# A change to a kernel

A Trainium2 kernel in Tile. Each change is traced through the code before it is run; then its result is given, and at the end why.

## The inputs

From the reference program:

~~~python
kernel_name = 'mk_gnn_resnorm_d1_gnn_r8_8e77fd'
~~~

The reference program's inputs, by name, type and shape:

~~~text
x: float32 [12500, 128]
src: int32 [412500]
dst: int32 [412500]
edge_attr_64: float32 [412500, 64]
L0_gnn_Wn: float32 [128, 128]
L0_gnn_bn: float32 [128]
L0_gnn_Wq: float32 [128, 128]
L0_gnn_bq: float32 [128]
L0_gnn_Wk: float32 [128, 128]
L0_gnn_bk: float32 [128]
L0_gnn_Wv: float32 [128, 128]
L0_gnn_bv: float32 [128]
L0_gnn_We: float32 [64, 128]
L0_gnn_be: float32 [128]
L0_gnn_A1: float32 [384, 128]
L0_gnn_b1: float32 [128]
L0_gnn_A2: float32 [128, 8]
L0_gnn_b2: float32 [8]
L0_gnn_gamma: float32 [128]
L0_gnn_beta: float32 [128]
~~~

## The kernel

This version passes the check below. Parts that the changes do not touch are left out, as marked.

~~~python
from contextlib import ExitStack
import numpy as np
import concourse.bass as bass
import concourse.tile as tile
from concourse import bass_isa, mybir
from concourse._compat import with_exitstack
from concourse.masks import make_identity
FP = mybir.dt.float32
BF = mybir.dt.bfloat16
I32 = mybir.dt.int32
U8 = mybir.dt.uint8
AF = mybir.ActivationFunctionType
ALU = mybir.AluOpType
AX = mybir.AxisListType
PSUM = bass.MemoryType.PSUM
DRAM = bass.MemoryType.DRAM
P = 128
D = 128
DE = 64
H = 8
EPS = 1e-5
SLOPE = 0.2
NB = 7
GT = 8
CG = 4
BLKS = 6
XA = 3
SPAN = 42
NP = 6
CUTS = 0, 0.1266, 0.2804, 0.4615, 0.6427, 0.8238, 1
TABS = 2
WIDTH = 14
HOLD = 7
LATE = 3
R = 4
WR = 260
CH = 52
FIRST = 39
# ... lines 39 to 43 left out
        def means(g0, g1):
            return [
                (min(e, g1 * GT * P) - g0 * GT * P) * max(0, -(-(n - b) // nb)) / n
                for b in range(nb)
            ]
        self.tiles = [
            max(-(-int(np.ceil(m + 4.4 * m**0.5)) // P) for m in means(*part))
            for part in self.parts
        ]
# ... lines 53 to 65 left out
    def bounds(self):
        out = []
        first = np.arange(self.nb + 1) * self.cap
        for p in range(NP):
            lo = first + np.array(self.lo[p] + [0]) if p < TABS else first
            end = first + np.array([self.tiles[p] * P] * self.nb + [self.trash])
            out.append(np.stack([first, lo, end]))
        return np.array(out, np.float32)
def general(
    ctx, tc, n_edges, x, xT, src, dst, ea, pack, rows_b, A2, b2, gamma, beta, out,
):
# ... lines 77 to 79 left out
    T = src.shape[1]
    G = T // GT
    HALF = GT * P // 2
    const = ctx.enter_context(tc.tile_pool(name="gconst", bufs=1))
    dram = ctx.enter_context(tc.tile_pool(name="gdram", bufs=1, space=DRAM))
    tq = dram.tile([rows, D], FP, name="tq")
    tk = dram.tile([rows, D], FP, name="tk")
    tv = dram.tile([rows, D], FP, name="tv")
    acc = [dram.tile([rows + P, D], FP, name=f"acc{r}") for r in range(R)]
    srcI = const.tile([P, T], I32)
    nc.sync.dma_start(out=srcI, in_=src)
    nc.vector.tensor_scalar(srcI, srcI, rows - 1, None, op0=ALU.min)
    dstI = const.tile([P, T], I32)
    nc.sync.dma_start(out=dstI, in_=dst)
    ident = const.tile([P, P], FP)
    make_identity(nc, ident)
    below = const.tile([P, P], FP)
# ... lines 97 to 101 left out
    spare = const.tile([P, 1], FP)
    nc.gpsimd.iota(spare, pattern=[[0, 1]], base=rows, channel_multiplier=1,
                   allow_small_or_imprecise_dtypes=True)
    eps = const.tile([P, 1], FP)
    nc.vector.memset(eps, EPS)
    def row_bcast(ap, n, name):
        t = const.tile([P, n], FP, name=name)
        nc.scalar.dma_start(out=t, in_=ap.to_broadcast([P, n]))
        return t
# ... lines 111 to 113 left out
    A2s = const.tile([D, H], FP)
    nc.scalar.dma_start(out=A2s, in_=A2)
    We2 = const.tile([P, 2, D], FP)
    with tc.tile_pool(name="gprep", bufs=1) as prep, tc.tile_pool(
        name="gnodes", bufs=3
    ) as nodes, tc.tile_pool(name="gpprep", bufs=1, space=PSUM) as pprep, tc.tile_pool(
        name="gpnode", bufs=4, space=PSUM
    ) as pnode:
        zero = prep.tile([P, (nb + 1) * D], FP)
# ... lines 123 to 130 left out
        banks = [pprep.tile([P, 2 * D], FP, name=name) for name in ("pw", "pe", "pb")]
# ... lines 132 to 136 left out
        for g in range(nb // NB):
            xt = nodes.tile([D, NB, P], FP)
            nc.sync.dma_start(out=xt, in_=xT[:, g * NB : (g + 1) * NB, :])
            ns = nodes.tile([P, 4, NB, D], FP)
            for j in range(NB):
                pn = pnode.tile([P, 4 * D], FP)
# ... lines 143 to 153 left out
    srcF = const.tile([P, T], FP)
    nc.vector.tensor_copy(srcF, srcI)
    toSpare = const.tile([P, T], FP)
    nc.vector.tensor_scalar(toSpare, srcF, -1.0, spare, op0=ALU.mult, op1=ALU.add)
    def gather(to, table, idx, t):
        nc.gpsimd.indirect_dma_start(
            out=to, out_offset=None, in_=table[:, :],
            in_offset=bass.IndirectOffsetOnAxis(ap=idx[:, t : t + 1], axis=0),
        )
    S = const.tile([P, T], FP)
    with tc.tile_pool(name="gea", bufs=3) as eap, tc.tile_pool(
        name="ggath", bufs=3
    ) as gp, tc.tile_pool(name="ghid", bufs=4) as hp, tc.tile_pool(
        name="gph", bufs=5, space=PSUM
    ) as php, tc.tile_pool(name="gpsc", bufs=2, space=PSUM) as pscp:
        for c0 in range(0, G, CG):
            ng = min(CG, G - c0)
            nt = ng * GT
            eat = eap.tile([P, CG, HALF], FP)
            nc.sync.dma_start(out=eat[:, :ng, :], in_=ea[:, c0 : c0 + ng, :])
            psc = pscp.tile([P, CG * GT, H], FP)
            for gi in range(ng):
                t0 = (c0 + gi) * GT
                qg = gp.tile([P, GT, D], FP)
                kg = gp.tile([P, GT, D], FP)
# ... lines 179 to 181 left out
                for h in range(2):
                    ph = php.tile([D, HALF], FP)
# ... lines 184 to 190 left out
                    low = hp.tile([D, HALF], FP)
                    nc.scalar.activation(low, ph, AF.Copy, scale=SLOPE)
                    hm = hp.tile([D, HALF], FP)
# ... lines 194 to 199 left out
            z = hp.tile([P, CG * GT, H], FP)
# ... lines 201 to 204 left out
            zl = hp.tile([P, CG * GT, H], FP)
# ... lines 206 to 217 left out
    mx = const.tile([P, 1], FP)
    nc.vector.tensor_reduce(mx, S, AX.X, ALU.max)
    mxa = const.tile([P, 1], FP)
    nc.gpsimd.partition_all_reduce(mxa, mx, P, bass_isa.ReduceOp.max)
    nmx = const.tile([P, 1], FP)
    nc.vector.tensor_scalar(nmx, mxa, -1.0 / H, None, op0=ALU.mult)
    sm = const.tile([P, 1], FP)
    nc.scalar.activation(S, S, AF.Exp, bias=nmx, scale=1.0 / H, accum_out=sm)
    sma = const.tile([P, 1], FP)
    nc.gpsimd.partition_all_reduce(sma, sm, P, bass_isa.ReduceOp.add)
    rs = const.tile([P, 1], FP)
    nc.vector.reciprocal(rs, sma)
    nc.vector.tensor_scalar(S, S, rs, None, op0=ALU.mult)
    with tc.tile_pool(name="gvg", bufs=3) as vp, tc.tile_pool(
        name="gsel", bufs=2 * GT + 2
    ) as sp, tc.tile_pool(name="gscr", bufs=2) as scrp, tc.tile_pool(
        name="gidx", bufs=3
    ) as ip, tc.tile_pool(name="gso", bufs=3) as op_, tc.tile_pool(
        name="gpT", bufs=4, space=PSUM
    ) as pTp, tc.tile_pool(name="gpo", bufs=4, space=PSUM) as pop:
        def front(g):
            vg = vp.tile([P, GT, D], FP)
            for i in range(GT):
                gather(vg[:, i, :], tv, dstI, g * GT + i)
            cnt = ip.tile([P, GT], FP)
            sels = []
            for q in range(GT // 4):
                pT = pTp.tile([P, 4, P], FP)
# ... lines 246 to 250 left out
                for i in range(4):
                    j = q * 4 + i
                    t = g * GT + j
                    sel = sp.tile([P, P], FP)
# ... lines 255 to 258 left out
                    scr = scrp.tile([P, P], FP)
# ... lines 260 to 265 left out
            mv = ip.tile([P, GT], FP)
            nc.vector.scalar_tensor_tensor(
                mv, cnt, 1.0, toSpare[:, cols], op0=ALU.min, op1=ALU.mult
            )
            idx = ip.tile([P, GT], I32)
            nc.vector.tensor_tensor(idx, mv, srcF[:, cols], op=ALU.add)
            return vg, sels, idx
        def back(g, vg, sels, idx):
            so = op_.tile([P, GT, D], FP)
            for q in range(GT // 4):
                po = pop.tile([P, 4, D], FP)
# ... lines 277 to 294 left out
    with tc.tile_pool(name="gfin", bufs=2) as fp, tc.tile_pool(name="gst", bufs=4) as stp:
        for g in range(nb // NB):
            bl = slice(g * NB, (g + 1) * NB)
            xs = fp.tile([P, NB, D], FP)
            nc.scalar.dma_start(out=xs, in_=x[:, bl, :])
            parts = fp.tile([P, R, NB, D], FP)
            for r in range(R):
                nc.sync.dma_start(
                    out=parts[:, r, :, :],
                    in_=acc[r][:rows, :].rearrange("(p b) d -> p b d", p=P)[:, bl, :],
                )
            y = fp.tile([P, NB, D], FP)
            nc.vector.tensor_add(y, parts[:, 0, :, :], parts[:, 1, :, :])
            y2 = fp.tile([P, NB, D], FP)
            nc.gpsimd.tensor_add(y2, parts[:, 2, :, :], parts[:, 3, :, :])
            nc.vector.tensor_add(y, y, y2)
            two_norms(nc, fp, stp, y, xs, gamma_b, beta_b, eps, out[:, bl, :])
def load_weights(nc, prep, pack, rows_b):
    pk = prep.tile([D, pack.shape[1] + 2 * D], FP, name="pk")
    bias = prep.tile([P, 5, D], FP, name="bias")
    cut = 7 * D
    nc.sync.dma_start(out=pk[:, 2 * D : 2 * D + cut], in_=pack[:, :cut])
    nc.scalar.dma_start(
        out=bias[:, 2:5, :].rearrange("p s d -> p (s d)"), in_=rows_b.to_broadcast([P, 3 * D])
    )
    nc.scalar.dma_start(out=pk[:, 2 * D + cut :], in_=pack[:, cut:])
    nc.vector.memset(bias[:, 1, :], 0.0)
    return pk, bias
def first_layer(nc, banks, pk, bias):
    W = pk[:, : 4 * D].rearrange("k (s d) -> k s d", s=4)
# ... lines 325 to 341 left out
def two_norms(nc, fp, stp, y, xs, gamma_b, beta_b, eps, out, norms=None):
    def stats(y):
        mv = stp.tile([P, NB, 2], FP)
        for j in range(NB):
            st = stp.tile([P, 6], FP)
            nc.vector.bn_stats(st, y[:, j, :])
            nc.vector.bn_aggr(mv[:, j, :], st)
        sd = stp.tile([P, NB], FP)
        nc.scalar.activation(sd, mv[:, :, 1], AF.Sqrt, bias=eps)
        rstd = stp.tile([P, NB], FP)
        nc.vector.reciprocal(rstd, sd)
        return mv, rstd
    def normed(to, y, mv, rstd):
        if norms is not None:
            off = stp.tile([P, NB], FP)
            nc.vector.scalar_tensor_tensor(
                off, mv[:, :, 0], -1.0, rstd, op0=ALU.mult, op1=ALU.mult
            )
            for j in range(NB):
# ... lines 361 to 365 left out
        for j in range(NB):
            nc.vector.tensor_scalar(
                to[:, j, :], y[:, j, :], mv[:, j, 0:1], rstd[:, j : j + 1],
                op0=ALU.subtract, op1=ALU.mult,
            )
    def wide(b):
        return b.rearrange("p (o d) -> p o d", o=1).to_broadcast([P, NB, D])
    n1 = fp.tile([P, NB, D], FP)
# ... lines 374 to 377 left out
    o = fp.tile([P, NB, D], FP)
# ... lines 379 to 383 left out
):
    nc = tc.nc
    nb = plan.nb
    T = src.shape[1]
    G = T // GT
    NBK = nb + 1
    EG = GT * P
    const = ctx.enter_context(tc.tile_pool(name="const", bufs=1))
    dram = ctx.enter_context(tc.tile_pool(name="dram", bufs=1, space=DRAM))
    qtab = dram.tile([P, nb, 3 * D], BF, name="qtab")
    kvtab = dram.tile([nb * P, 6 * D], BF, name="kvtab")
    htab = dram.tile([P, nb, D], FP, name="htab")
    xtab = dram.tile([P, nb, D], FP, name="xtab")
    atab = [dram.tile([P, nb, D], FP, name=f"atab{p}") for p in range(NP)]
    rtab = [dram.tile([plan.rows, WR], FP, name=f"rtab{k}") for k in range(TABS)]
    dtab = dram.tile([G, EG], U8, name="dtab")
    stab = dram.tile([G, 1], I32, name="stab")
    ident = const.tile([P, P], FP)
    make_identity(nc, ident)
    identB = const.tile([P, P], BF)
    nc.vector.tensor_copy(identB, ident)
    iotaE = const.tile([P, P, 4], BF)
    nc.gpsimd.iota(iotaE, pattern=[[1, P], [0, 4]], base=0, channel_multiplier=0,
                   allow_small_or_imprecise_dtypes=True)
    iotaP = const.tile([P, 1], FP)
    nc.gpsimd.iota(iotaP, pattern=[[0, 1]], base=0, channel_multiplier=1,
                   allow_small_or_imprecise_dtypes=True)
    eps = const.tile([P, 1], FP)
# ... lines 412 to 416 left out
    zeros = dram.tile([P, fmax, WR], FP, name="zeros")
    empty = None
    def empties(pool):
        nonlocal empty
        empty = pool.tile([P, fmax, WR], FP, name="empty")
        nc.gpsimd.memset(empty, 0.0)
        nc.sync.dma_start(out=zeros, in_=empty)
    def fill(k, n):
        b, top = 0, plan.tiles[k]
        while b < nb:
            m = 1
            while m < n and b + m < nb and plan.fill[k][b + m] == plan.fill[k][b]:
                m += 1
            a = plan.cap // P - plan.fill[k][b]
            if a < top:
                yield b, m, a, top - a
            b += m
    def fill_top(k, n):
        top, most = plan.tiles[k], plan.cap // P
        if top < most:
            for b in range(0, nb, n):
                yield b, min(n, nb - b), top, most - top
# ... lines 439 to 451 left out
    WeS = const.tile([P, D], FP)
    TM = max(min(2, WIDTH // t) * t for t in plan.tiles)
    work = ctx.enter_context(ExitStack())
    pool = lambda name, bufs, **k: work.enter_context(tc.tile_pool(name=name, bufs=bufs, **k))
    hp = pool("hid", 2)
    wts = hp.tile([D, TM * P], FP, name="hm")
# ... lines 458 to 461 left out
    def kv_rows(c):
        return kvtab[c * NB * P : (c + 1) * NB * P, :].rearrange("(p b) w -> p (b w)", p=P)
# ... lines 464 to 483 left out
    pscp = pool("psc", 1, space=PSUM)
    psmp = pool("psm", 2, space=PSUM)
    tab_pool = ctx.enter_context(ExitStack())
    xp, np_, tmp = (
        tab_pool.enter_context(tc.tile_pool(name=name, bufs=bufs))
        for name, bufs in (("xq", 2), ("nq", 1), ("eq", 1))
    )
    bad = const.tile([P, 4 + 2 * NP], FP)
    nc.vector.memset(bad, -1.0)
    blk = const.tile([P, T], BF)
    srcl = const.tile([P, T], U8)
    twin = const.tile([P, T], U8)
    start = const.tile([1, G], I32)
    chunks = [(0, min(FIRST, G))] + [(g, min(g + CH, G)) for g in range(FIRST, G, CH)]
    mm = const.tile([P, 2, len(chunks)], FP)
    nc.vector.memset(mm, 0.0)
    def edges(tmp, c, size):
# ... lines 501 to 503 left out
        if c:
            dI = tmp.tile([size, EG], I32, name="dI")
            nc.sync.dma_start(out=dI[:m, :], in_=dst_g[g0:g1, :])
            sI = tmp.tile([P, size * GT], I32, name="sI")
# ... lines 508 to 511 left out
        first = tmp.tile([size, 1], FP, name="first")
# ... lines 513 to 516 left out
        db = tmp.tile([size, EG], U8, name="db")
        nc.vector.tensor_scalar(db[:m, :], dI[:m, :], first[:m, :], None, op0=ALU.subtract)
        dl = tmp.tile([size, EG], BF, name="dl")
        nc.vector.tensor_scalar(dl[:m, :], dI[:m, :], first[:m, :], None, op0=ALU.subtract)
        row = tmp.tile([size, 1], I32, name="row")
# ... lines 522 to 530 left out
        q = tmp.tile([P, size * GT], FP, name="q")
        qm, sm = q[:, : m * GT], sI[:, : m * GT]
        nc.vector.tensor_scalar(
            qm, sm, 1.0 / nb, 0.5 / nb - 0.5, op0=ALU.mult, op1=ALU.add
        )
        nc.vector.tensor_scalar(qm, qm, 1.5 * 2.0**23, None, op0=ALU.add)
# ... lines 537 to 539 left out
        pad = tmp.tile([P, size * GT], FP, name="pad")
        nc.vector.tensor_scalar(
            pad[:, : m * GT], sm, nb * P - 0.5, float(nb), op0=ALU.is_gt, op1=ALU.mult
        )
        yield
        nc.vector.scalar_tensor_tensor(qm, qm, -float(nb), sm, op0=ALU.mult, op1=ALU.add)
        bf = blk[:, ts]
        nc.vector.tensor_add(bf, qm, pad[:, : m * GT])
        bg = bf.rearrange("p (g t) -> p g t", t=GT)
        tw = tmp.tile([P, size * GT], BF, name="tw")
        nc.vector.memset(tw, 0.0)
        tg = tw[:, : m * GT].rearrange("p (g t) -> p g t", t=GT)
        for d in range(1, GT):
            if d % 2:
                yield
            same = tmp.tile([P, size, GT], BF, name="same")
# ... lines 556 to 560 left out
    dI0 = tmp.tile([CH, EG], I32, name="dI")
    sI0 = tmp.tile([P, CH * GT], I32, name="sI")
    def load_first():
        m = chunks[0][1]
        nc.sync.dma_start(out=dI0[:m, :], in_=dst_g[:m, :])
        nc.sync.dma_start(out=xt0, in_=xN[:, 0, :, :])
        nc.sync.dma_start(out=sI0[:, : m * GT], in_=src[:, : m * GT])
    xt0 = xp.tile([D, NB, P], FP, name="xt")
    with tc.tile_pool(name="prep", bufs=1) as prep:
        bank = psmp.tile([P, 4 * P], FP, name="psm")
        banks = bank[:, : 2 * D], bank[:, 2 * D :], pscp.tile([P, 4 * P], FP, name="psc")
# ... lines 572 to 574 left out
        nodes = [
            php.tile([P, 4 * P], FP, name="ph"), php.tile([P, 4 * P], FP, name="ph"),
            psmp.tile([P, 4 * P], FP, name="psm"),
            pkvp.tile([P, 2, 2, 2 * D], FP, name="pkv").rearrange("p h i w -> p (h i w)"),
        ]
        sp = np_.tile([P, NB, 3, 2, D], BF, name="sp1")
# ... lines 581 to 601 left out
        for to, of in ((Wkv, W[:, 1:3, :]), (bias_kv, bias[:, 1:3, :]), (WeS, We_)):
            nc.vector.tensor_copy(to, of)
        for to, of in ((Wqh, W[:, 0:4:3, :]), (bias_qh, bias[:, 0:4:3, :])):
# ... lines 605 to 608 left out
    A2s = const.tile([D, 32], FP)
    b2_c = const.tile([P, 1], FP)
    headsum = const.tile([P, 4], FP)
    def heads_consts():
        nc.vector.memset(A2s, 0.0)
        nc.sync.dma_start(out=A2s[:, :H], in_=A2)
        nc.vector.memset(b2_c, 0.0)
        nc.vector.memset(headsum, 0.0)
        for j in range(4):
            nc.sync.dma_start(out=b2_c[32 * j : 32 * j + H, :], in_=b2)
            nc.vector.memset(headsum[32 * j : 32 * j + 32, j : j + 1], 1.0)
    def spans():
        lim = const.tile([P, 2], FP)
        for i, (op, most) in enumerate(((ALU.max, SPAN - 1.0), (ALU.min, 0.0))):
            nc.vector.tensor_reduce(lim[:, i : i + 1], mm[:, i, :], AX.X, op)
            sign = 1.0 if op == ALU.max else -1.0
            nc.vector.tensor_scalar(
                bad[:, i : i + 1], lim[:, i : i + 1], sign, -sign * most, op0=ALU.mult, op1=ALU.add
            )
    node = const.tile([P, 1], FP)
# ... lines 629 to 631 left out
    spare = const.tile([P, 1], FP)
# ... lines 633 to 636 left out
    above = const.tile([P, P], BF)
# ... lines 638 to 642 left out
    rest = const.tile([P, P], BF)
# ... lines 644 to 650 left out
    for t in sorted(set(plan.tiles)):
        placed[t] = const.tile([P, t], FP, name=f"placed{t}")
        nc.gpsimd.iota(placed[t], pattern=[[1, t]], base=-t * P, channel_multiplier=t,
                       allow_small_or_imprecise_dtypes=True)
    def begin(p):
        pcs[p] = pcp.tile([P, 4 * P], FP, name="pc")[:, :NBK]
        nc.tensor.matmul(
            pcs[p], ident[0:NP, p : p + 1].to_broadcast([NP, P]), firsts[0], start=True,
            stop=False, skip_group_check=True,
        )
    def make(p):
        g0, g1 = plan.parts[p]
        def load(g):
            if g >= G:
                return
            if g % 2 == 0:
                m = min(2, G - g)
                eat = eap.tile([P, 2, EG // 2], FP)
                nc.sync.dma_start(out=eat[:, :m, :], in_=ea[:, g : g + m, :])
                dstb = eap.tile([P, 2, EG], U8)
# ... lines 671 to 682 left out
            kvs = kvp.tile([P, 2 * D], BF)
# ... lines 684 to 691 left out
        def onehots(g):
            if g >= G:
                return
            oh = lp.tile([P, 2, NBK, 4], BF)
# ... lines 696 to 703 left out
            four = one.tile([P, NBK, 4], BF, name="four")
            nc.vector.tensor_add(four, oh[:, 0, :, :], oh[:, 1, :, :])
            few[g] = lp.tile([P, NBK, 2], BF, name="few")
            nc.vector.tensor_add(few[g], four[:, :, :2], four[:, :, 2:])
            ohd = wp.tile([P, EG], BF)
            nc.vector.tensor_scalar(ohd, data[g][1], node, None, op0=ALU.is_equal)
            ohds[g], ohs[g] = ohd, oh
        def count(g, m):
            for i in range(GT // 4):
                nc.tensor.matmul(
                    pcs[p + (g >= g1)], m, few[g][:, :, i], start=False, stop=False, skip_group_check=True
                )
        def before(g):
            if g >= G:
                return
            if g == g1:
                ended()
                begin(p + 1)
            elif p == 0 and g == plan.gate:
                gated()
            count(g, above)
        def masked(g):
            if g >= G:
                return
            ats[g] = one.tile([P, GT, NBK], FP, name="ats")
            nc.vector.tensor_tensor(
                ats[g].rearrange("p (h t) b -> p h t b", h=2),
                pcs[p + (g >= g1)].rearrange("p (o q b) -> p o q b", o=1, q=1)
                .to_broadcast([P, 2, 4, NBK]),
                ohs.pop(g).rearrange("p h b t -> p h t b"), op=ALU.mult,
            )
        def places(g):
            if g >= G:
                return
            pos = lp.tile([P, GT], FP)
            nc.vector.tensor_reduce(pos, ats.pop(g), AX.X, ALU.add)
            idx = ixp.tile([P, GT], I32)
            nc.vector.scalar_tensor_tensor(
                idx, pos, float(plan.rows - GT), twin[:, g * GT : (g + 1) * GT],
                op0=ALU.min, op1=ALU.add,
            )
            idxs[g] = idx
        def after(g):
            if g < G:
                count(g, rest)
                few.pop(g)
        def rows(g, j):
            (eat, _, kvs), ohd = data[g], ohds[g]
            pk = pkvp.tile([P, 2, 2, 2 * D], FP, name="pkv")
# ... lines 753 to 767 left out
        def evacuate(g, j, pk):
            rec = rp.tile([P, 2, 2, WR], FP)
# ... lines 770 to 790 left out
        def limits():
            lims[p] = [one.tile([P, NBK], FP, name=name) for name in ("low", "high")]
            for i, lim in enumerate(lims[p]):
                nc.sync.dma_start(
                    out=lim, in_=bounds[p, i + 1 : i + 2, :].to_broadcast([P, NBK])
                )
        def worst(a, b, to, c):
            nc.vector.tensor_tensor(to, a, b, op=ALU.subtract)
            nc.vector.tensor_reduce(bad[:, c : c + 1], to, AX.X, ALU.max)
        def gated():
            runf = one.tile([P, NBK], FP, name="run")
            nc.vector.tensor_copy(runf, pcs[p])
            worst(runf, lims[p][0], runf, 3 + 2 * NP)
        def ended():
            runf = one.tile([P, NBK], FP, name="run")
# ... lines 806 to 810 left out
            masks[p] = maskp.tile([P, nb * max(plan.tiles)], BF, name="mask")
# ... lines 812 to 817 left out
        if p == 0:
            firsts.append(const.tile([NP, NBK], FP, name="firsts"))
# ... lines 820 to 857 left out
    NU = len(units)
    ref = const.tile([P, NU + 1], FP)
    nc.gpsimd.memset(ref, 3e38)
    sums = const.tile([P, NU], FP)
    nc.gpsimd.memset(sums, 0.0)
    refs = const.tile([P, nb], FP)
    last = [NU]
    state = {}
    def sums_of(bp):
# ... lines 867 to 890 left out
        def do(step, fn, *args, late=0):
            steps.setdefault(max(step, 0), []).append((late, fn, args))
        def load(i):
            p, bs, t = units[i]
            cap, n, m = plan.cap, plans[i][0], len(bs)
            rt = bp.tile([P, TM, WR], FP, name="rt")
            nc.sync.dma_start(
                out=rt[:, :n, :].rearrange("p (u t) w -> p u (t w)", u=m),
                in_=rtab[p % TABS][bs[0] * cap : (bs[0] + m) * cap, :]
                .rearrange("(u c) w -> u c w", u=m)[:, : t * P, :]
                .rearrange("u (p t) w -> p u (t w)", p=P),
            )
            state[i] = dict(rt=rt, hm={}, oh={}, sel={})
        def load_q(i):
            bs = units[i][1]
            qs = qp.tile([P, 2, 3, D], BF, name="qs")
            nc.sync.dma_start(
                out=qs[:, : len(bs), :, :].rearrange("p b s d -> p b (s d)"),
                in_=qtab[:, bs[0] : bs[-1] + 1, :],
            )
            state[i]["qs"] = qs
        def sources(i):
            st, nt = state[i], plans[i][0]
            st["sl"] = slp.tile([P, TM], BF, name="sl")
            p, bs, t = units[i]
            nc.vector.scalar_tensor_tensor(
                st["sl"][:, :nt], masks[p][:, bs[0] * t : (bs[-1] + 1) * t], -1e30,
                st["rt"][:, :nt, 2 * D], op0=ALU.mult, op1=ALU.add,
            )
        def turn(i):
            st, nt = state[i], plans[i][0]
            st["pT"] = pscp.tile([P, 4 * P], FP, name="psc")
            nc.tensor.matmul(
                st["pT"][:nt, :P], st["sl"][:, :nt], identB, start=True, stop=True
            )
        def turned(i):
            st, nt = state[i], plans[i][0]
            st["slT"] = scp.tile([TM, P], U8, name="slT")
            nc.vector.tensor_scalar(
                st["slT"][:nt, :], st.pop("pT")[:nt, :P], 0.0, None, op0=ALU.max
            )
        def put(i):
            st, nt = state[i], plans[i][0]
            st["row"] = srow.tile([TM, P], U8, name="row")
            nc.sync.dma_start(out=st["row"][:nt, :], in_=st.pop("slT")[:nt, :])
        def spread(i):
            st, nt = state[i], plans[i][0]
            st["rowB"] = rowp.tile([P, TM * P], U8, name="rowB")
            nc.sync.dma_start(
                out=st["rowB"][:, : nt * P],
                in_=st.pop("row")[:nt, :].rearrange("t e -> (t e)")[None, :]
                .to_broadcast([P, nt * P]),
            )
        def onehot(i, t0, n, k):
            st = state[i]
            st["oh"][k] = op_.tile([P, 4 * P], BF, name="ohT")
            nc.vector.tensor_scalar(
                st["oh"][k][:, : n * P], st["rowB"][:, t0 * P : (t0 + n) * P], iotaP, None,
                op0=ALU.is_equal,
            )
        def hidden(i, t0, c, n, k):
            st = state[i]
            oh = st["oh"].pop(k)
            ph = php.tile([D, 4 * P], FP, name="ph")
# ... lines 955 to 969 left out
            if c == 0:
                st["hm"][t0 - c] = hp.tile([D, TM * P], FP, name="hm")
            st["ph", k] = ph
        def sloped(i, t0, c, n, k):
            hm = state[i]["hm"][t0 - c][:, c * P : (c + n) * P]
            nc.scalar.activation(hm, state[i]["ph", k][:, : n * P], AF.Copy, scale=SLOPE)
        def leaky(i, t0, c, n, k):
            hm, ph = state[i]["hm"][t0 - c][:, c * P : (c + n) * P], state[i].pop(("ph", k))
            nc.vector.tensor_tensor(hm, ph[:, : n * P], hm, op=ALU.max)
        def slices(m):
            sw = -(-m // 4)
            return sw, [(j, min(sw, m - j)) for j in range(0, m, sw)]
        def scores(i, t0, m):
# ... lines 983 to 985 left out
            psc = pscp.tile([P, 4 * P], FP, name="psc")
# ... lines 987 to 993 left out
                (32 * q, 32 * q + 32, n) for q, (_, n) in enumerate(sl) if q >= full
            ]
        def biased(i):
            st = state[i]
            psc, pieces = st["z"]
            z = zp_.tile([P, 4 * P], FP, name="z")
            st["z"] = z, pieces
            for p0, p1, n in pieces:
                nc.scalar.activation(
                    z[p0:p1, : n * P], psc[p0:p1, : n * P], AF.Identity, bias=b2_c[p0:p1, :]
                )
        def leaky_scores(i):
            z, pieces = state[i]["z"]
            for p0, p1, n in pieces:
                zs = z[p0:p1, : n * P]
                nc.vector.scalar_tensor_tensor(zs, zs, SLOPE, zs, op0=ALU.mult, op1=ALU.max)
        def heads(i, t0, m):
            st = state[i]
            sw, sl = slices(m)
            if t0 == 0:
                st["psS"] = psmp.tile([P, 4 * P], FP, name="psm")
            z = st.pop("z")[0]
            for j in range(sw):
                nv = sum(n > j for _, n in sl)
                nc.tensor.matmul(
                    st["psS"][:, t0 + j : t0 + j + (nv - 1) * sw + 1 : sw],
                    z[: 32 * nv, j * P : (j + 1) * P], headsum[: 32 * nv, :nv],
                    start=True, stop=True,
                )
        def maxima(i):
            st, nt = state[i], plans[i][0]
            st["S"] = scp.tile([P, TM], FP, name="S")
            nc.vector.scalar_tensor_tensor(
                st["S"][:, :nt], st["sl"][:, :nt], 0.0, st["psS"][:, :nt],
                op0=ALU.min, op1=ALU.add,
            )
            st["mx"] = scp.tile([P, 1], FP, name="mx")
            nc.vector.tensor_reduce(st["mx"], st["S"][:, :nt], AX.X, ALU.max)
        def maximum(i):
            st = state[i]
            psS = st["psS"]
            nc.tensor.matmul(
                psS[:, :P], st.pop("mx").to_broadcast([P, P]), ident, start=True, stop=True
            )
        def reference(i):
            st, u = state[i], i
            psS = st["psS"]
            m1 = scp.tile([P, 1], FP, name="m1")
            nc.vector.tensor_reduce(m1, psS[:, :P], AX.X, ALU.max)
            nc.vector.scalar_tensor_tensor(
                ref[:, u : u + 1], m1, -1.0 / H, ref[:, last[0] : last[0] + 1],
                op0=ALU.mult, op1=ALU.min,
            )
            last[0] = u
        def weights(i):
            st, nt, u = state[i], plans[i][0], i
            st["w"] = scp.tile([P, TM], FP, name="w")
            nc.scalar.activation(
                st["w"][:, :nt], st.pop("S")[:, :nt], AF.Exp, bias=ref[:, u : u + 1],
                scale=1.0 / H, accum_out=sums[:, u : u + 1],
            )
        def select(i, t0, n):
            st = state[i]
            ohs = selp.tile([P, P, 4], BF, name="ohs")
            nc.vector.tensor_tensor(
                ohs[:, :, :n], iotaE[:, :, :n],
                st["sl"][:, t0 : t0 + n].rearrange("p (o t) -> p o t", o=1)
                .to_broadcast([P, P, n]),
                op=ALU.is_equal,
            )
            st["sel"][t0] = ohs
        def weigh(i, t0, n):
            st = state[i]
            ohs = st["sel"].pop(t0)
            ohw = selp.tile([P, 4, P], FP, name="ohw")
            for j in range(n):
                nc.scalar.activation(
                    ohw[:, j, :], ohs[:, :, j], AF.Copy, scale=st["w"][:, t0 + j : t0 + j + 1]
                )
            st["sel"][t0] = ohw
        def before_it(i):
            p, bs, _ = units[i]
            if p:
                old = oldp.tile([P, 2, D], FP, name="old")
                nc.sync.dma_start(out=old[:, : len(bs), :], in_=atab[p - 1][:, bs[0] : bs[-1] + 1, :])
                state[i]["old"] = old
        def lowered(i):
            p, bs, _ = units[i]
            here, m = refs[:, bs[0] : bs[-1] + 1], len(bs)
            if p:
                state[i]["by"] = scp.tile([P, 2], FP, name="by")
                nc.scalar.activation(
                    state[i]["by"][:, :m], here, AF.Exp, bias=ref[:, i : i + 1], scale=-1.0
                )
            nc.scalar.activation(here, ref[:, i : i + 1].to_broadcast([P, m]), AF.Copy)
        def add(i, t0, n):
            st, t = state[i], units[i][2]
            ohw = st["sel"].pop(t0)
            for j in range(n):
                u, k = divmod(t0 + j, t)
                nc.tensor.matmul(
                    st["psS"][:, (1 + u) * P : (2 + u) * P], ohw[:, j, :],
                    st["rt"][:, t0 + j, D : 2 * D], start=(k == 0), stop=(k == t - 1),
                )
        def total(i):
            st, (p, bs, _) = state[i], units[i]
            m, psS = len(bs), st.pop("psS")
            st["part"] = scp.tile([P, 2, D], FP, name="part")
            if p == 0:
                nc.vector.tensor_copy(
                    st["part"][:, :m, :].rearrange("p u d -> p (u d)"), psS[:, P : (1 + m) * P]
                )
                return
            old, by = st.pop("old"), st.pop("by")
            for u in range(m):
                nc.vector.scalar_tensor_tensor(
                    st["part"][:, u, :], old[:, u, :], by[:, u : u + 1],
                    psS[:, (1 + u) * P : (2 + u) * P], op0=ALU.mult, op1=ALU.add,
                )
        def store(i):
            p, bs, _ = units[i]
            nc.sync.dma_start(
                out=atab[p][:, bs[0] : bs[-1] + 1, :], in_=state.pop(i)["part"][:, : len(bs), :]
            )
        for i, (nt, nk, s0, load_at, f, e, turn_at) in enumerate(plans):
            do(load_at, load, i)
            do(s0 - turn_at - 2 - e, sources, i)
            do(s0 - turn_at, turn, i)
            do(s0 - turn_at + 1 + e, turned, i)
            do(s0 - turn_at + 1 + e, put, i)
            do(s0 - turn_at + 3 + 2 * e, spread, i)
            do(s0 - 9, load_q, i)
            for k in range(nk):
                c = 4 * k
                n, s = min(4, nt - c), s0 + 2 * k
                do(s - 1 - e, onehot, i, c, n, k)
                do(s, hidden, i, c, c, n, k)
                do(s + 1, sloped, i, c, c, n, k, late=1)
                do(s + 2, leaky, i, c, c, n, k, late=1)
            z = s0 + 2 * nk + 1
            do(z, scores, i, 0, nt)
            do(z + 1 + e, biased, i)
            do(z + 2 + e, leaky_scores, i)
            do(z + 3 + 2 * e, heads, i, 0, nt)
            do(f, maxima, i)
            do(f + 1, maximum, i, late=1)
            do(f + 2 + e, reference, i)
            do(f + 3 + e, weights, i)
            do(f - 1, before_it, i)
            do(f + 6 + e, lowered, i)
            for j, t0 in enumerate(range(0, nt, 4)):
                n = min(4, nt - t0)
                do(f + 1 + e + 2 * j, select, i, t0, n)
                do(f + 3 + e + 2 * j, weigh, i, t0, n)
                do(f + 5 + e + 2 * j, add, i, t0, n)
            do(f + 5 + e + 2 * j + 1, total, i)
            do(f + 5 + e + 2 * j + 4, store, i)
        tail = plans[NU - sum(p == NP - 1 for p, _, _ in units)][3]
        closing(bp, do, tail, f + 3 + e, f + 5 + e + 2 * j + 4)
        order = lambda at: [(fn, args) for _, fn, args in sorted(at, key=lambda x: x[0])]
        return [order(steps.get(s, [])) for s in range(max(steps) + 1)], [
            max(starts[p] - HOLD, ends[p - 1] + 1) if p else 0 for p in range(NP)
        ]
    def closing(bp, do, s0, s1, s2):
        gb = {}
        def wide(b):
            return b.rearrange("p (o d) -> p o d", o=1).to_broadcast([P, NB, D])
        def three(b, k):
            return b[:, k * NB * D : (k + 1) * NB * D].rearrange("p (b d) -> p b d", d=D)
        def rows_x(g):
            gb["x", g] = t = rp.tile([P, 2, 2, WR], FP, name="rec")
            t = t.rearrange("p a b w -> p (a b w)")
            nc.sync.dma_start(out=three(t, 0), in_=x[:, g * NB : (g + 1) * NB, :])
            nc.sync.dma_start(out=t[:, NB * D : NB * D + D], in_=beta.to_broadcast([P, D]))
        def moved(g):
            t = gb["x", g].rearrange("p a b w -> p (a b w)")
            nc.gpsimd.tensor_add(three(t, 0), three(t, 0), wide(t[:, NB * D : NB * D + D]))
        def put_x(g):
            t = gb.pop(("x", g)).rearrange("p a b w -> p (a b w)")
            nc.sync.dma_start(out=xtab[:, g * NB : (g + 1) * NB, :], in_=three(t, 0))
        def load_gamma():
            gb["gamma"] = eap.tile([P, 2, EG // 2], FP, name="eat")[:, 0, :D]
            nc.sync.dma_start(out=gb["gamma"], in_=gamma.to_broadcast([P, D]))
        for g in range(ng):
            do(s0 + 24 + 12 * g, rows_x, g)
            do(s0 + 30 + 12 * g, moved, g)
            do(s0 + 34 + 12 * g, put_x, g)
        do(s0 + 30, load_gamma)
        def factors():
            fac, zz = (hp.tile([P, TM * P], FP, name="hm") for i in range(2))
            gb["ones"] = zz[:, NU : NU + P]
            nc.vector.memset(gb["ones"], 1.0)
            gb["nm"] = ref[:, last[0] : last[0] + 1]
            gb["facs"] = fac[:, NU : NU + nb]
            gb["fac"], gb["zz"] = fac[:, :NU], zz[:, :NU]
            nc.scalar.activation(gb["fac"], ref[:, :NU], AF.Exp, bias=gb["nm"], scale=-1.0)
        def whole():
            gb["zp"] = scp.tile([P, 1], FP, name="zp")
            nc.vector.tensor_mul(gb["zz"], sums, gb["fac"])
            nc.vector.tensor_reduce(gb["zp"], gb["zz"], AX.X, ALU.add)
        def spread_z():
            gb["pm"] = psmp.tile([P, 4 * P], FP, name="psm")
            nc.tensor.matmul(gb["pm"][:, 1:2], gb["ones"], gb["zp"], start=True, stop=True)
        def over_z():
            gb["rs"] = scp.tile([P, 1], FP, name="rs")
            nc.vector.reciprocal(gb["rs"], gb["pm"][:, 1:2])
        def lowered_all():
            nc.scalar.activation(gb["facs"], refs, AF.Exp, bias=gb["nm"], scale=-1.0)
        def scaled_all():
            nc.vector.tensor_scalar(gb["facs"], gb["facs"], gb["rs"], None, op0=ALU.mult)
        def checked(k):
            if k == 0:
                gb["bd"] = scp.tile([P, 1], FP, name="bd")
                nc.vector.tensor_reduce(gb["bd"], bad, AX.X, ALU.max)
            elif k == 1:
                nc.tensor.matmul(
                    gb["pm"][0:1, P : 2 * P], gb["bd"], ident, start=True, stop=True
                )
            else:
                b1x = scp.tile([1, 1], FP, name="b1x")
                nc.vector.tensor_reduce(b1x, gb["pm"][0:1, P : 2 * P], AX.X, ALU.max)
                nc.vector.tensor_scalar(flag, b1x, 0.0, None, op0=ALU.is_gt)
        do(s1, factors)
        do(s1 + 1, whole)
        do(s1 + 2, spread_z)
        do(s1 + 3, over_z)
        do(s1 + 3, lowered_all)
        do(s1 + 4, scaled_all)
        do(s1 + 1, checked, 0)
        do(s1 + 5, checked, 1)
        do(s1 + 7, checked, 2)
        def fetch(st):
            bl = st["bl"]
            rt = bp.tile([P, TM, WR], FP, name="rt").rearrange("p t w -> p (t w)")
            for k, (name, of) in enumerate((("hs", htab), ("part", atab[NP - 1]), ("xs", xtab))):
                st[name] = three(rt, k)
                nc.sync.dma_start(out=st[name], in_=of[:, bl, :])
        pairs = max(1, min(2, WIDTH // plan.tiles[NP - 1]))
        def diagonals(st):
            b0, b1 = st["bl"].start // pairs * pairs, st["bl"].stop
            n = -(-(b1 - b0) // pairs)
            rec = rp.tile([P, 2, 2, WR], FP, name="rec").rearrange("p a b w -> p (a b w)")
            dg = rec[:, : n * P].rearrange("p (n d) -> p n d", n=n)
            nc.gpsimd.tensor_tensor(
                dg, ident.rearrange("p (o d) -> p o d", o=1).to_broadcast([P, n, P]),
                gb["facs"][:, b0:b1:pairs].rearrange("p (n o) -> p n o", o=1)
                .to_broadcast([P, n, P]),
                op=ALU.mult,
            )
            st["dg"] = lambda b: dg[:, (b - b0) // pairs, :]
        def joined(st):
            g = st["bl"].start // NB
            if g % 3 == 0:
                pk = pkvp.tile([P, 2, 2, 2 * D], FP, name="pkv").rearrange("p h i w -> p h (i w)")
                st["y"] = pk[:, 0, :], pk[:, 1, :]
            elif g % 3 == 1:
                st["y"] = [php.tile([P, 4 * P], FP, name="ph") for _ in range(2)]
            else:
                st["y"] = (
                    pscp.tile([P, 4 * P], FP, name="psc"), pcp.tile([P, 4 * P], FP, name="pc")
                )
            for k, to in enumerate(st["y"]):
                m = min(4, NB - 4 * k)
                nc.tensor.matmul(
                    to[:, : m * P], ident,
                    st["hs"][:, 4 * k : 4 * k + m, :].rearrange("p b d -> p (b d)"),
                    start=True, stop=False,
                )
                for j in range(m):
                    nc.tensor.matmul(
                        to[:, j * P : (j + 1) * P], st["dg"](st["bl"].start + 4 * k + j),
                        st["part"][:, 4 * k + j, :], start=False, stop=(j == m - 1),
                    )
        def of(st, k, j):
            if k == 1:
                return st["y"][j // 4][:, j % 4 * P : (j % 4 + 1) * P]
            return st["n1"][:, j, :]
        def spread(st, k, j0, j1):
            if k == 1 and j0 == 0:
                own = (oldp, "old") if st["bl"].start // NB % 2 else (scp, "part")
                st["sm"] = own[0].tile([P, 2, D], FP, name=own[1])
            sm = st["sm"][:, k - 1, :]
            st["mv", k] = mv = sm[:, : 2 * NB].rearrange("p (b s) -> p b s", s=2)
            st["rstd", k], st["off", k] = sm[:, 2 * NB : 3 * NB], sm[:, 3 * NB : 4 * NB]
            for j in range(j0, j1):
                s6 = sm[:, 4 * NB + 6 * j : 4 * NB + 6 * j + 6]
                nc.vector.bn_stats(s6, of(st, k, j))
                nc.vector.bn_aggr(mv[:, j, :], s6)
        def root(st, k):
            nc.scalar.activation(st["rstd", k], st["mv", k][:, :, 1], AF.Sqrt, bias=eps)
        def scales(st, k):
            nc.vector.reciprocal(st["rstd", k], st["rstd", k])
            nc.vector.scalar_tensor_tensor(
                st["off", k], st["mv", k][:, :, 0], -1.0, st["rstd", k],
                op0=ALU.mult, op1=ALU.mult,
            )
        def normed(st, k):
            if k == 1:
                rec = rp.tile([P, 2, 2, WR], FP, name="rec").rearrange("p a b w -> p (a b w)")
                st["n1"] = three(rec, 0)
            for j in range(NB):
                nc.scalar.activation(
                    st["n1"][:, j, :], of(st, k, j), AF.Identity,
                    bias=st["off", k][:, j : j + 1], scale=st["rstd", k][:, j : j + 1],
                )
        def gained(st):
            nc.gpsimd.tensor_mul(st["n1"], st["n1"], wide(gb["gamma"]))
            nc.gpsimd.tensor_add(st["n1"], st["n1"], st["xs"])
        def leave(st):
            nc.sync.dma_start(out=out[:, st["bl"], :], in_=st["n1"])
        groups = [dict(bl=slice(g * NB, (g + 1) * NB)) for g in range(ng)]
        def at(s, t, fn, *args):
            if 0 <= t < ng:
                do(s, fn, groups[t], *args)
        first = s1 + 6
        for t in range(-4, ng + 3):
            s = first + t
            at(s, t + 4, fetch)
            at(s, t + 2, diagonals)
            at(s, t + 1, joined)
            at(s, t - 1, normed, 1)
            at(s, t, spread, 1, 0, 3)
            at(s, t - 3, scales, 2)
            at(s, t, spread, 1, 3, NB)
            at(s, t, root, 1)
            at(s, t - 3, normed, 2)
            at(s, t - 3, leave)
            at(s, t - 2, spread, 2, 0, 4)
            at(s, t, scales, 1)
            at(s, t - 2, spread, 2, 4, NB)
            at(s, t - 2, root, 2)
            at(s, t - 1, gained)
    def tables():
        jobs = [(True, c) for c in range(1, ng)] + [(False, g) for g in range(ng)]
        slots = {}
        def do(at, fn, *args):
            slots.setdefault(at, []).append((fn, args))
        def load_x(job):
            kv, g = job["of"]
            job["xt"] = xp.tile([D, NB, P], FP, name="xt")
            nc.sync.dma_start(
                out=job["xt"], in_=xN[:, g, :, :] if kv else xT[:, g * NB : (g + 1) * NB, :]
            )
        def product(job, n, b, m):
            kv, _ = job["of"]
            if b == 0:
                job["sp"] = np_.tile([P, NB, 3, 2, D], BF, name=f"sp{job['i'] % 2}")
                if not kv:
                    job["h"] = np_.tile([P, NB, D], FP, name=f"h{job['i'] % 2}")
            from_pool, name = ((php, "ph"), (php, "ph"), (pscp, "psc"), (psmp, "psm"))[n % 4]
            ph = from_pool.tile([P, 4 * P], FP, name=name)
            w = Wkv if kv else Wqh
            for k in range(m):
                to = ph[:, 2 * D * k : 2 * D * (k + 1)]
                nc.tensor.matmul(
                    to, job["xt"][:, b + k, :], w.rearrange("k s d -> k (s d)"),
                    start=(k == 0), stop=(k == m - 1),
                )
            job["ph", b] = ph[:, : 2 * D * m].rearrange("p (b t d) -> p b t d", b=m, t=2)
        def biased(job, b, m):
            kv, _ = job["of"]
            at, bias = (
                (job["ph", b][:, :, 1, :], bias_kv[:, 1:2, :].to_broadcast([P, m, D])) if kv
                else (
                    job["ph", b],
                    bias_qh.rearrange("p (o s) d -> p o s d", o=1).to_broadcast([P, m, 2, D]),
                )
            )
            nc.vector.tensor_tensor(at, at, bias, op=ALU.add)
        def piece(job, b, m, s):
            kv, _ = job["of"]
            sp = job["sp"]
            if kv:
                return job["ph", b], sp[:, b : b + m, s, :, :]
            sq = sp.rearrange("p b s t d -> p (b s t d)")[:, : NB * 3 * D].rearrange(
                "p (b s o d) -> p b s o d", b=NB, s=3, o=1
            )
            return job["ph", b][:, :, 0:1, :], sq[:, b : b + m, s, :, :]
        def rounded(job, b, m, s):
            of, to = piece(job, b, m, s)
            nc.scalar.activation(to, of, AF.Copy)
        def own(job, b, m):
            nc.scalar.activation(job["h"][:, b : b + m, :], job["ph", b][:, :, 1, :], AF.Copy)
        def left(job, b, m, s):
            of, less = piece(job, b, m, s)
            to = of if s == 0 else piece(job, b, m, s + 1)[1]
            nc.vector.tensor_tensor(to, of, less, op=ALU.subtract)
        def put(job):
            kv, g = job["of"]
            sp = job["sp"].rearrange("p b s t d -> p (b s t d)")
            if kv:
                nc.sync.nop()
                write = nc.sync.dma_start(out=kv_rows(g), in_=sp).ins
                tc.declare_no_dep(write, group="kvs", reason="rows that no window has reached")
                tc.add_to_no_dep_group(f"kv{g}", write)
                made_rows[0] = g
            else:
                made_rows[0] = ng
                bl = slice(g * NB, (g + 1) * NB)
                nc.sync.dma_start(out=htab[:, bl, :], in_=job["h"])
                nc.sync.dma_start(
                    out=qtab[:, bl, :],
                    in_=sp[:, : NB * 3 * D].rearrange("p (b w) -> p b w", b=NB),
                )
        n = 0
        for i, of in enumerate(jobs):
            job = dict(of=of, i=i)
            do(max(2 * n - 8, 0), load_x, job)
            for b in range(0, NB, 2):
                m, t = min(2, NB - b), 2 * n
                do(t, product, job, n, b, m)
                do(t + 1, biased, job, b, m)
                do(t + 2, rounded, job, b, m, 0)
                if not of[0]:
                    do(t + 2, own, job, b, m)
                do(t + 4, left, job, b, m, 0)
                do(t + 5, rounded, job, b, m, 1)
                do(t + 6, left, job, b, m, 1)
                n += 1
            do(t + 8, put, job)
        for t in range(max(slots) + 1):
            for fn, args in slots.get(t, []):
                fn(*args)
            yield
    def later():
        for c in range(1, len(chunks)):
            yield from edges(tmp, c, CH)
            yield
    def covered():
        most = np_.tile([1, G], FP, name="most")
        g = 0
        while g < G:
            h = g
            while h < G and ready.get(h, ng) == ready.get(g, ng):
                h += 1
            nc.vector.memset(most[:, g:h], float(3 * NB * P * ready.get(g, ng) - P))
            g = h
        nc.vector.tensor_tensor(most, start, most, op=ALU.subtract)
        nc.vector.tensor_reduce(bad[0:1, 2 + 2 * NP : 3 + 2 * NP], most, AX.X, ALU.max)
    with tc.manual_schedule():
        done = 0
        for p in range(NP + 1):
            a = make(p) if p < NP else iter(())
            na = 6 * (plan.parts[p][1] - plan.parts[p][0]) if p < NP else 0
            if p == 1:
                steps, starts = sums_of(pool("blk", BLKS))
            here = done
            until = 0 if p == 0 else starts[p] if p < NP else len(steps)
            n0 = na * 9 // 10
            fills = []
            if p == 0:
                i0 = 0
                for k, i1 in enumerate((6 * plan.gate - 12, n0)):
                    pieces = list(fill(k, 2))
                    fills += [
                        (i0 + (i1 - i0) * j // len(pieces), (k, *piece))
                        for j, piece in enumerate(pieces)
                    ]
                    i0 = i1
            if 0 < p <= TABS:
                pieces = list(fill_top(p - 1, 2))
                fills = [
                    (na // 8 + na * j // (2 * len(pieces)), (p - 1, *piece, zeros))
                    for j, piece in enumerate(pieces)
                ]
            fills = fills[::-1]
            tabs, made, nt = tables() if p == 0 else iter(()), 0, 2 * (2 * ng - 1) * -(-NB // 2) + 9
            more, sent, ne = later() if p == 0 else iter(()), 0, 11 * (len(chunks) - 1)
            for i, _ in enumerate(a):
                if p == 0 and i == 60:
                    heads_consts()
                while fills and fills[-1][0] <= i:
                    fill_piece(*fills.pop()[1])
                while made < nt and made * n0 < i * nt:
                    next(tabs, None)
                    made += 1
                while sent < ne and sent * n0 < i * ne:
                    next(more, None)
                    sent += 1
                while done < until and (done - here) * na < i * (until - here):
                    for fn, args in steps[done]:
                        fn(*args)
                    done += 1
            while done < until:
                for fn, args in steps[done]:
# ... lines 1479 to 1488 left out
def kernel_body(tc, n, n_edges, x, xT, src, dst, dst_g, bounds, xN, *rest):
    nc = tc.nc
    plan = Plan(n, n_edges, x.shape[1], src.shape[1] // GT)
    with tc.tile_pool(name="flag", bufs=1) as fpool:
        flag = fpool.tile([1, 1], I32)
        with ExitStack() as ctx:
            sorted_path(ctx, tc, plan, flag, x, xT, src, dst, dst_g, bounds, xN, *rest)
        other = nc.values_load(flag[0:1, 0:1], min_val=0, max_val=1)
        with tc.If(other > 0):
            with ExitStack() as ctx:
                general(ctx, tc, n_edges, x, xT, src, dst, *rest)
def kernel(**inputs):
# ... lines 1501 to 1509 left out
    def padded(v, rows, fill=0):
        o = np.full((rows, *v.shape[1:]), fill, v.dtype)
        o[: v.shape[0]] = v
        return o
# ... lines 1514 to 1539 left out
    for name, v in ins.items():
        v = np.ascontiguousarray(v)
        arrays[f"in_{name}"] = v
        args.append(
            nc.dram_tensor(
# ... lines 1545 to 1547 left out
    out = nc.dram_tensor("out_0", (P, nb, d), FP, kind="ExternalOutput").ap()
# ... lines 1549 to 1553 left out
~~~

## The check

Each version is built for the chip and then run in the instruction-level simulator with its race detector on. The run must end, and the outputs must be finite and agree with the reference within bounds. A version can fail by a data race, a semaphore race, a deadlock, NaN or inf, wrong values, a read of memory that it has not written, or a refusal by the build. The simulator fills memory that was never written with NaN and refuses most reads of bytes that still belong to an earlier tile. Tile gives a tile its slot at its first write; tiles of one tag take their slots in the order in which the code first writes them, while other ready work may be reordered; a deadlock over slots is found when the kernel is built. The race detector takes semaphore waits and drains, with what follows from them, as order. Queue order serves between TensorE's matmuls and transposes, except in the row-tile case below; on another engine it does not order a compute instruction's write after an earlier compute instruction's read, whatever the distance. It also counts as data races, when nothing orders them, two engines on one PSUM bank and 32-partition quadrant, reads included; two matmuls from different row tiles of one tiling mode into one bank and quadrant; and two Pool instructions in which different Q7 cores both read or both write the same 16 partitions, the cores being counted from each operand's start partition. A wait on an engine's compute instruction covers its earlier compute instructions. Most reads of SBUF or PSUM bytes last written under another tensor's name are refused, padding included.

## Change 1, to the kernel above

~~~diff
--- before.py
+++ after.py
@@ -1193,6 +1193,7 @@
             nc.vector.tensor_reduce(gb["zp"], gb["zz"], AX.X, ALU.add)
         def spread_z():
             gb["pm"] = psmp.tile([P, 4 * P], FP, name="psm")
+            gb["mv"] = psmp.tile([P, 4 * P], FP, name="psm")
             nc.tensor.matmul(gb["pm"][:, 1:2], gb["ones"], gb["zp"], start=True, stop=True)
         def over_z():
             gb["rs"] = scp.tile([P, 1], FP, name="rs")
@@ -1273,7 +1274,8 @@
                 own = (oldp, "old") if st["bl"].start // NB % 2 else (scp, "part")
                 st["sm"] = own[0].tile([P, 2, D], FP, name=own[1])
             sm = st["sm"][:, k - 1, :]
-            st["mv", k] = mv = sm[:, : 2 * NB].rearrange("p (b s) -> p b s", s=2)
+            c = 2 * NB * (2 * (st["bl"].start // NB) + k - 1)
+            st["mv", k] = mv = gb["mv"][:, c : c + 2 * NB].rearrange("p (b s) -> p b s", s=2)
             st["rstd", k], st["off", k] = sm[:, 2 * NB : 3 * NB], sm[:, 3 * NB : 4 * NB]
             for j in range(j0, j1):
                 s6 = sm[:, 4 * NB + 6 * j : 4 * NB + 6 * j + 6]
~~~

### Trace

1. The diff, hunk by hunk.
   - `spread_z` gains `gb["mv"] = psmp.tile([P, 4 * P], FP, name="psm")`. It is a third kind of user of tag "psm", whose pool is `pool("psm", 2, space=PSUM)`: two slots of one 2 KiB bank.
   - `spread(st, k, j0, j1)` gains `c = 2 * NB * (2 * g + k - 1)`, with g the group number. `mv` moves from `sm[:, :14]` in SBUF to columns c to c+14 of that bank. Its writer is `bn_aggr`. Its readers are `root`, and `scales` with one `scalar_tensor_tensor`.

2. Are the columns in range and disjoint? c is 0 for g=0, k=1; 14 for g=0, k=2; 28 for g=1, k=1. For g=13, k=2 it is 14*27 = 378, ending at 392. The bank holds 512, so up to 18 groups fit. Every (g, k) has its own 14 columns.

3. Are the operands legal? `bn_aggr` writes fp32 from VectorE to PSUM, and the Trainium skill's PSUM page allows 4-byte writes. `root` reads PSUM on ScalarE, which is allowed. In `scales`, only `mv` is in PSUM, while `rstd` and `off` stay in `sm`. In `normed(k)` the bias and scale are `off` and `rstd`, both SBUF. For k=1, `bn_stats` reads one PSUM tensor into SBUF `s6`. No instruction has two PSUM tensor inputs.

4. Is anything read unwritten? `root(st, k)` follows both spreads for that k, and all seven pairs are written by j = 0..6. That closes it. VectorE and ScalarE now share one bank, but through one tile, and tracked dependencies serialize same-bank access.

5. Who holds the two "psm" slots when `mv` is first written? A slot is taken at the first write, not in `spread_z`. The order of first writes is psS of the last but one unit, psS of the last unit, `pm`, `mv`. With f, e, j of the last unit, s1 = f + 3 + e.
   - psS(last) is written by `heads`, before f, and last read in `total` at f+5+e+2j+1 = s1+3+2j.
   - `pm` is written at s1+2 and last read by `checked(2)` at s1+7.
   - `mv` is first written by `bn_aggr` in `spread(1, 0, 3)` of group 0. With `first = s1 + 6` and t = 0, that is step s1+6.
   So `pm` still has a reader at s1+7, and only psS(last) could free a slot in time. It must be freed before s1+6, so 3+2j must be at most 5 (in `steps`, a tie would depend on registration).

6. What is j? `for j, t0 in enumerate(range(0, nt, 4))` leaves j = ceil(nt/4)-1. `fetch` places three blocks of NB*D = 896 in an "rt" tile of TM*260 floats, so TM must be at least 2688/260, which means 11. With TM = min(2, 14//t)*t, that gives pairs of 6 or 7 tiles, or single blocks of 11 or more. The last part has nearly the share of the widest (0.1762 against 0.1811). A full last unit then has nt of 11 to 14, so j = 2 or 3. Then `total(last)` is at s1+7 or s1+9. The unit list is partly left out; a lone odd last block of 6 or 7 tiles would give j = 1 and escape.

7. Is that consistent with the passing code? `store(last)` is at s1+6+2j and the last `fetch` at s1+ng+1. With j = 3 the store is at s1+12, and ng = 14 gives a fetch at s1+15. ng = 14 means nb = 98, an even count, so the last unit is a full pair. The constants WIDTH 14 and 7 tiles fit this.

8. Can the wait resolve? `bn_aggr` at s1+6 is on VectorE and waits for psS(last) or `pm` to be released. `total(last)` is VectorE work at s1+9 (or s1+7), and `checked(2)` is VectorE work at s1+7. Both are issued later on the same engine. All of these steps run under `tc.manual_schedule()`, so the emitted order stands and neither reader can move ahead. VectorE waits for its own later instruction. The suspicion is followed to a failure: a slot cycle.

9. Would the old placement have waited? There `mv` lay in `sm`, from tag "old" or "part", and `pm` was the last "psm" tile, so nothing came after it for that pool. The new tile is the sole reason for the wait.

10. Weighing. Columns, dtypes and coverage close. The slot cycle is met first, while slots are assigned at build, before any simulated value. The forecast is a deadlock over the two "psm" slots. The remaining doubt is the last unit's width in left-out lines, and how strictly the manual schedule fixes order.

Verdict before the run: it deadlocks (chance of passing: 17 in 100).

### Result

The version deadlocked.

~~~text
DeadlockException: Deadlock detected!
Tile psm_72908 (needed by I-72986, InstBNStatsAggregate from kernel.py::1283) is waiting for a slot of tag 'psm' (without tag= or offset=, a tile's tag is its name) of pool 'psm' (bufs=2); all of that tag's slots are held by psm_72834, psm_72907.
Tile pkv_73058 (needed by I-73059, InstMatmult from kernel.py::1258) is waiting for a slot of tag 'pkv' (without tag= or offset=, a tile's tag is its name) of pool 'pkv' (bufs=1); all of that tag's slots are held by pkv_72950.
Tile rt_73052 (needed by I-73053, InstDMACopy from kernel.py::1231) is waiting for a slot of tag 'rt' (without tag= or offset=, a tile's tag is its name) of pool 'blk' (bufs=6); all of that tag's slots are held by rt_72910, rt_72920, rt_72937, rt_72944, rt_72967, rt_73005.
If the tiles on a line above must be live at the same time, raise bufs= for their tag or give some of them another tag.
  line 1551, in kernel: with tile.TileContext(nc) as tc:
~~~

## Trying a fix

Step 5, completed by step 8, found it: psm_72908 is `gb["mv"]`, needed by I-72986; psm_72834 and psm_72907 are the last psS and `pm`. The pkv and rt lines follow. The repair needs no third tile: `pm` has columns 256 to 511 free.

~~~diff
--- before.py
+++ after.py
@@ -1194,5 +1194,4 @@
         def spread_z():
             gb["pm"] = psmp.tile([P, 4 * P], FP, name="psm")
-            gb["mv"] = psmp.tile([P, 4 * P], FP, name="psm")
             nc.tensor.matmul(gb["pm"][:, 1:2], gb["ones"], gb["zp"], start=True, stop=True)
         def over_z():
@@ -1275,6 +1274,6 @@
                 st["sm"] = own[0].tile([P, 2, D], FP, name=own[1])
             sm = st["sm"][:, k - 1, :]
-            c = 2 * NB * (2 * (st["bl"].start // NB) + k - 1)
-            st["mv", k] = mv = gb["mv"][:, c : c + 2 * NB].rearrange("p (b s) -> p b s", s=2)
+            c = 2 * P + 2 * NB * (2 * (st["bl"].start // NB % (P // (2 * NB))) + k - 1)
+            st["mv", k] = mv = gb["pm"][:, c : c + 2 * NB].rearrange("p (b s) -> p b s", s=2)
             st["rstd", k], st["off", k] = sm[:, 2 * NB : 3 * NB], sm[:, 3 * NB : 4 * NB]
             for j in range(j0, j1):
~~~

The statistics join a tile that already holds its slot, so the third request is gone. Nine groups of 28 columns run from 256 to 508, clear of columns 1 and 128 to 255; group g+9 reuses columns long after the `scales` of group g. The risk is the bank shared by the `checked` matmul, VectorE and ScalarE, but tile tracking serializes it, and `start=True` clears no data. A second fault hidden behind the deadlock remains possible but unlikely. Chance of passing: 88 in 100.

The patched version passed the check.

The pass confirms that the statistics can stay in PSUM with no third "psm" tile; the patched version was not run on a chip. The patch cures the fault. It gives up the separate bank, so the first `bn_aggr` now follows the `checked(1)` matmul on the same bank, and from a tenth group on columns are reused. The 12500 rows of `x` make 14 groups, so such reuse occurred. No other printed tile takes a "psm" slot after `pm`. That psm_72834 is the last psS is an inference from the order of first writes.

## Why change 1 failed

The rule comes from the message and the code: tag 'psm' has `bufs=2`, a tile takes its slot at its first write, and `tc.manual_schedule()` keeps the emitted order on each engine. A slot passes on only if the last use of its holder can run without the first write of the tile that waits. Here `total` and `checked(2)` come later on VectorE than that first write, so neither can. On another engine a later place need not block: the message shows the matmul I-73059 and the DMA I-73053, both emitted later, already waiting for slots of their own.

Before the change, `mv` lay in `sm`, and `pm` was the last "psm" tile, so no later tile waited for a slot of that tag.

On a chip. The build stops while the instructions are being ordered, so no program exists and nothing reaches a chip.

The trace in hindsight. The forecast before the first run was right, and steps 5 and 8 decided it.

False in step 1: "a third kind of user of tag "psm"". The printed users are `bank`, the prep `nodes`, `product` in `tables`, `psS` and `pm`, so `mv` is the sixth.

False in step 6: "against 0.1811". The widest share is 0.6427-0.4615 = 0.1812.

The 14 groups of steps 2 and 7 follow from the 12500 rows of `x`. Step 6's j of 2 or 3 rested on left-out unit lists. Its bound of 11 holds for `TM`, a maximum over all parts, and not for the last part alone; a last pair of 5 tiles each would have nt = 10, which still gives j = 2. The deadlock settles the doubt about the width: with j = 1, `total` at s1+5 would have freed the slot before s1+6. It also speaks for the manual order being kept. The pass of the patched version does not decide whether j is 2 or 3.

To carry over. When a change adds a tile to a full tag under a manual schedule, find its first write and check that the last use of a current holder can run without it. It cannot when it is placed later on the same engine, or when it depends on work that is.
